# A change to a kernel

A Trainium2 kernel in raw Bass. Each change is traced through the code before it is run; then its result is given, and at the end why.

## The inputs

From the reference program:

~~~python
kernel_name = 'mk_vit_tower_d2_tok_img256_r4_e4b103'
~~~

The reference program's inputs, by name, type and shape:

~~~text
x: float32 [4, 3, 224, 224]
L0_tok_ln1_g: float32 [192]
L0_tok_ln1_b: float32 [192]
L0_tok_W1: float32 [192, 64]
L0_tok_b1: float32 [64]
L0_tok_ln2_g: float32 [64]
L0_tok_ln2_b: float32 [64]
L0_tok_Wp1: float32 [64, 64]
L0_tok_bp1: float32 [64]
L0_tok_lnp_g: float32 [64]
L0_tok_lnp_b: float32 [64]
L0_tok_Wp2: float32 [64, 64]
L0_tok_bp2: float32 [64]
L0_attn_wq: float32 [64, 64]
L0_attn_wk: float32 [64, 64]
L0_attn_wv: float32 [64, 64]
L0_attn_wa: float32 [64, 128]
L0_attn_wg: float32 [64, 64]
L0_attn_wo: float32 [64, 64]
L0_attn_gn_weight: float32 [64]
L0_attn_gn_bias: float32 [64]
L0_attn_bias: float32 [64]
L0_ffn_sW1: float32 [64, 64]
L0_ffn_sb1: float32 [64]
L0_ffn_sW2: float32 [64, 128]
L0_ffn_sb2: float32 [128]
L0_ffn_sW3: float32 [128, 64]
L0_ffn_sb3: float32 [64]
L0_ffn_eW1: float32 [4, 64, 128]
L0_ffn_eb1: float32 [4, 128]
L0_ffn_eW2: float32 [4, 128, 64]
L0_ffn_eb2: float32 [4, 64]
L0_ffn_eW3: float32 [4, 64, 64]
L0_ffn_eb3: float32 [4, 64]
L0_ffn_gW: float32 [64, 4]
L0_ffn_gb: float32 [4]
L1_attn_Q: float32 [8, 32, 64]
L1_attn_K: float32 [8, 32, 64]
L1_attn_VO: float32 [8, 64, 64]
L1_ffn_router_w: float32 [8, 64]
L1_ffn_w1: float32 [8, 64, 64]
L1_ffn_b1: float32 [8, 64]
L1_ffn_w2: float32 [8, 64, 64]
L1_ffn_b2: float32 [8, 64]
~~~

## The kernel

This version passes the check below. Parts that the changes do not touch are left out, as marked.

~~~python
from contextlib import ExitStack
import numpy as np
import concourse.bass as bass
from concourse import mybir
from concourse.alu_op_type import AluOpType as ALU
F32 = mybir.dt.float32
F32R = mybir.dt.float32r
ACT = mybir.ActivationFunctionType
AX = mybir.AxisListType
B, C, IMG, PS = 4, 3, 224, 8
NP = IMG // PS
TOK = NP * NP
HALF = TOK // 2
HCOL = NP // 2
D = 64
FEAT = C * PS * PS
KF = FEAT // 2
REP = 3
EPS = 1e-5
T = 112
NT = TOK // T
HEADS, R = 8, 32
HG = 4
NH = B * HEADS
TURN = 3
LEAD = 12
E0, E1 = 4, 8
GT = 98
NGT = HALF // GT
HROWS = 98
GROUPS = 7
class Tally:
    def __init__(self, start=0):
        self.n, self.reg = start, 0
    def one(self):
        self.n += 1
        return 1
    def now(self):
        return self.reg + self.n
    def next(self):
        return self.reg + self.n + 1
def repeat(engine, start, stop, per, body):
    before = {t: t.n for t in per}
    with engine.Fori(start, stop) as i:
        for t, k in per.items():
            t.reg = (i - start) * k if start else i * k
        body(i)
        for t, k in per.items():
            assert t.n - before[t] == k, (t.n - before[t], k)
    for t, k in per.items():
        t.n, t.reg = before[t] + k * (stop - start), 0
TABLE_A = [("ident", 128), ("center", 128), ("mean", 128), ("w1", 2 * D), ("wp1", 128), ("wp2", 128),
           ("wg", 128), ("wo", 128), ("sw1", 128), ("ew1", E0 * 2 * 128), ("ew2", E0 * D),
           ("ew3", E0 * 128), ("sw2", 2 * 128), ("sw3", D), ("gw", 2 * E0), ("eb3", 128),
           ("sel0", E0 * 128), ("gb", 2 * E0), ("idx0", E0),
           ("qk", 2 * 2 * 2 * 128), ("vo", HEADS * D), ("fold", D), ("e63", 1),
           ("ln1_g", 2), ("ln1_b", 2), ("b1", 1), ("ln2_g", 1), ("ln2_b", 1), ("bp1", 1),
           ("lnp_g", 1), ("lnp_b", 1), ("bp2", 1), ("gn_w", 1), ("gn_b", 1), ("abias", 1),
           ("sb1", 1), ("eb1", E0), ("sb2", 1), ("eb2", E0), ("sb3", 1)]
TABLE_B = [("ident", 128), ("center", 128), ("mean", 128), ("router", 2 * E1), ("mw1", E1 * 128),
           ("mw2", E1 * 128), ("mb2", 128), ("sel1", E1 * 128), ("idx1", E1), ("mb1", E1)]
def columns(table):
    at, out = 0, {}
    for name, n in table:
        out[name] = (at, at + n)
        at += n
    return out, at
COLS_A, WIDTH_A = columns(TABLE_A)
COLS_B, WIDTH_B = columns(TABLE_B)
def build(nc, x, table_a, table_b, out):
    ctx = ExitStack()
    with ctx:
        def sem(name):
            return ctx.enter_context(nc.semaphore(name))
        def sb(stack, name, shape, dt=F32):
            return stack.enter_context(nc.sbuf_tensor(name, shape, dt))
        wb = sb(ctx, "wb", [128, WIDTH_B])
        H = sb(ctx, "H", [128, B, HALF])
        xhat = sb(ctx, "xhat", [128, B, HALF])
        eps = sb(ctx, "eps", [128, 1])
        VB = sb(ctx, "VB", [128, HEADS, 2 * D + 2])
        XV = sb(ctx, "XV", [T, B, NT, D])
        reg1 = ExitStack()
        X = sb(reg1, "X", [T, C, PS, IMG])
        xn = sb(reg1, "xn", [T, 2, 4, FEAT])
        xT = sb(reg1, "xT", [KF, 2, 2, 4 * T])
        bst = sb(reg1, "bst", [T, 2, 4, 6])
        mv = sb(reg1, "mv", [T, 2, 4, 2])
        sd = sb(reg1, "sd", [T, 2, 4])
        ri = sb(reg1, "ri", [T, 2, 4])
        state = sb(reg1, "state", [128, B, HALF])
        act = sb(reg1, "act", [128, B, HALF])
        h1 = sb(reg1, "h1", [128, E0, 2, HALF])
        h2 = sb(reg1, "h2", [128, E0, HALF])
        s1 = sb(reg1, "s1", [128, HALF])
        s2 = sb(reg1, "s2", [128, 2, HALF])
        sel0r = sb(reg1, "sel0r", [96, E0, 128], F32R)
        woy = sb(reg1, "woy", [128, 128])
        ycol = sb(reg1, "ycol", [128, 1])
        gate0 = Gate(lambda n, shape, dt=F32: sb(reg1, n, shape, dt), E0)
        wT0 = sb(reg1, "wT0", [96, HALF], F32R)
        reg1.close()
        reg1 = ExitStack()
        QKH = sb(reg1, "QKH", [128, 2, B * 2, TOK], F32R)
        QKL = sb(reg1, "QKL", [128, 2, B * 2, TOK], F32R)
        reg2 = ExitStack()
        wa = sb(reg2, "wa", [128, WIDTH_A])
        sq = sb(reg2, "sq", [128, B, HALF])
        rs = sb(reg2, "rs", [128, B, HALF])
        XF = sb(reg2, "XF", [D, B, TOK])
# ... lines 111 to 116 left out
        PT = sb(reg2, "PT", [T, 2, TOK])
        CT = sb(reg2, "CT", [128, 4 * T])
# ... lines 119 to 124 left out
        OUT = sb(reg2, "OUT", [T, 2 * B, NT * D])
# ... lines 126 to 134 left out
        OT = sb(reg1, "OT", [T, 2, 4, 128])
        reg1.close()
        row_store = [nc.dram_tensor(f"row_store{n}", (2, TOK), F32, kind="Internal").ap() for n in range(4)]
        P = ctx.enter_context(nc.psum_tensor("P", [128, 8, 512], F32))
        def bank(n, w=HALF):
            return P[:, n, 0:w]
        def A(name, rows=128):
            lo, hi = COLS_A[name]
            return wa[0:rows, lo:hi]
        def Bt(name, rows=128):
            lo, hi = COLS_B[name]
            return wb[0:rows, lo:hi]
        def col(name, n=0, rows=128):
            lo = COLS_A[name][0] + n
            return wa[0:rows, lo:lo + 1]
        def square_buf(S):
            return sqm if S == 5 else sq
        def rstd_buf(S):
            return rsm if S == 5 else rs
        TOK2, POOL3, GATE, MOE0, ATT, MOE1 = range(6)
        pixels_in, wa_in, wb_in = sem("pixels_in"), sem("wa_in"), sem("wb_in")
# ... lines 156 to 160 left out
        vo_full, vb_ready = sem("vo_full"), sem("vb_ready")
        centred, squared, var_full, rstd_ready, normed = (sem("centred"), sem("squared"), sem("var_full"),
                                                          sem("rstd_ready"), sem("normed"))
        main_full, t1_ready, silu_ready, h0_ready = sem("main_full"), sem("t1_ready"), sem("silu_ready"), sem("h0_ready")
        h_ready = sem("h_ready")
        logits_full, expo_in, expo_out, gates_ready = (sem("logits_full"), sem("expo_in"), sem("expo_out"),
                                                       sem("gates_ready"))
        hid_full, hid_done = sem("hid_full"), sem("hid_done")
        wbc_full, wbc_done, moe_full = sem("wbc_full"), sem("wbc_done"), sem("moe_full")
        qk_full, qk_hi, qk_lo = sem("qk_full"), sem("qk_hi"), sem("qk_lo")
        xv_full, xv_done, slots_set = sem("xv_full"), sem("xv_done"), sem("slots_set")
        slot_in = [sem(f"slot_in{s}") for s in range(4)]
        mrow_in = [sem(f"mrow_in{s}") for s in range(4)]
        rows_out = sem("rows_out")
        max_full, max_done, mhl_ready = sem("max_full"), sem("max_done"), sem("mhl_ready")
        turn_full, turn_done = sem("turn_full"), sem("turn_done")
        st_full, exp_done, av_done, ctx_done = sem("st_full"), sem("exp_done"), sem("av_done"), sem("ctx_done")
        proj_full, proj_done = sem("proj_full"), sem("proj_done")
        sums, join_full = sem("sums"), sem("join_full")
        out_full, out_copied, stored = sem("out_full"), sem("out_copied"), [sem(f"stored{b}") for b in range(B)]
        block = ctx.enter_context(nc.Block())
        H_AFTER = {GATE: 0, MOE0: B, ATT: 2 * B, MOE1: 3 * B}
        def hid_index():
            index, n = {}, 0
            for b in range(B + 1):
                if b >= 1:
                    for e in range(E0):
                        index["l2", b - 1, e] = n
                        n += 1
                    for h in range(2):
                        index["s2", b - 1, h] = n
                        n += 1
                    index["wT", b - 1] = n
                    n += 1
                if b < B:
                    for e in range(E0):
                        for h in range(2):
                            index["l1", b, e, h] = n
                            n += 1
                    index["s1", b] = n
                    n += 1
            base = n
            for b in range(B + 1):
                if b >= 1:
                    index["wT1", b - 1] = n
                    n += 1
                if b < B:
                    for e in range(E1):
                        index["g1", b, e] = n
                        n += 1
            return index, base
        HID, HID1 = hid_index()
        @block.sync
        def _(sync):
            for b in range(B):
                sync.dma_start(X[NP * b:NP * (b + 1), :, :, :].rearrange("i c p w -> i c (p w)"),
                               x[b].rearrange("c (i p) w -> i c (p w)", p=PS)).then_inc(pixels_in, 16)
            sync.dma_start(wb[:, :], table_b).then_inc(wb_in, 16)
            for b in range(B):
                sync.wait_ge(normed, 4 * ATT + b + 1)
                for h in range(2):
                    sync.dma_start(XF[:, b, h * HALF:(h + 1) * HALF],
                                   xhat[h * D:(h + 1) * D, b, :]).then_inc(xf_in[b], 16)
            sync.wait_ge(slots_set, 1)
            def fill(i, b, group, s):
                rows = slice(s * R, (s + 1) * R)
                for dst, src in ((Qs[0:R, s, :], QKH[rows, 0, i, :]), (Qs[R:2 * R, s, :], QKH[rows, 0, i, :]),
                                 (Qs[2 * R:3 * R, s, :], QKL[rows, 0, i, :]),
                                 (Ks[0:R, s, :], QKH[rows, 1, i, :]), (Ks[R:2 * R, s, :], QKL[rows, 1, i, :]),
                                 (Ks[2 * R:3 * R, s, :], QKH[rows, 1, i, :])):
                    sync.dma_start(dst.bitcast(F32), src.bitcast(F32)).then_inc(slot_in[s], 16)
                sync.dma_start(XVs[:, s, :], XV[:, b, :, :].rearrange("p t d -> p (t d)")).then_inc(slot_in[s], 16)
                sync.dma_start(VBs[:, s, :], VB[:, group * 4 + s, :]).then_inc(slot_in[s], 16)
            def max_rows(i, s):
                sync.wait_ge(turn_done, 4 * i + s + 1)
                n = 4 * i + s
                sync.dma_start(row_store[s].rearrange("r (t c) -> (r t) c", c=T), mT[:, :].bitcast(F32)).then_inc(rows_out, 16)
                sync.wait_ge(rows_out, 16 * n + 16)
                sync.dma_start(Qs[96:98, s, :].bitcast(F32), row_store[s]).then_inc(mrow_in[s], 16)
            for s in range(4):
                fill(0, 0, 0, s)
            max_rows(0, 0)
            def heads(i, b, group):
                for s in range(4):
                    max_rows(i + (s == 3), (s + 1) % 4)
                    sync.wait_ge(proj_full, 4 * i + s + 1)
                    fill(i + 1, b, group, s)
            def image(b):
                heads(2 * b, b, 1)
                heads(2 * b + 1, b + 1, 0)
            repeat(sync, 0, B - 1, {}, image)
            heads(2 * B - 2, B - 1, 1)
            for s in range(1, 4):
                max_rows(2 * B - 1, s)
            rows = out.rearrange("b (k i j) d -> b k i j d", k=REP, i=NP)
            for b in range(B):
                sync.wait_ge(out_copied, 2 * (b + 1))
                for k in range(REP):
                    for h in range(2):
                        for jj in range(4):
                            nct = 4 if jj < 2 else 3
                            dst = rows[b, k, :, :, :][:, h * HCOL + jj:h * HCOL + min(jj + 4 * (nct - 1) + 1, HCOL):4, :]
                            sync.dma_start(dst, OT[jj * NP:(jj + 1) * NP, b % 2, 0:nct, h * D:(h + 1) * D]).then_inc(stored[b], 16)
            for b in range(B):
                sync.wait_ge(stored[b], 16 * REP * 8)
        @block.scalar
        def _(scalar):
            scalar.dma_start(wa[:, :], table_a).then_inc(wa_in, 16)
            steps = Tally()
            def deviations(g, p):
                scalar.wait_ge(stats_ready, g + 1)
                nc.scalar.activation(sd[:, p, :], mv[:, p, :, 1], ACT.Sqrt, bias=eps[0:T, :]).then_inc(sd_ready, 1)
            def turned_patches(g, p):
                scalar.wait_ge(turned, g + 1)
                for k in range(2):
                    nc.scalar.activation(xT[:, p, k, :], P[0:KF, 2 * p + k, 0:4 * T], ACT.Identity,
                                         bias=col("ln1_b", k, KF), scale=col("ln1_g", k, KF)).then_inc(xT_ready, 1)
            def tokens_out(g, p):
                scalar.wait_ge(patch_full, g + 1)
                nc.scalar.activation(
                    state.rearrange("p b (j i) -> p b j i", i=NP)[:, :, bass.ds(2 * g, 2), :].rearrange("p b j i -> p j b i"),
                    P[:, 4 + p, 0:2 * T].rearrange("p (j b i) -> p j b i", j=2, b=B), ACT.Identity,
                    bias=col("b1")).then_inc(t0_done, 1)
            scalar.wait_ge(eps_set, 1)
            scalar.wait_ge(wa_in, 16)
            deviations(0, 0)
            deviations(1, 1)
            turned_patches(0, 0)
            def cycle(g, p):
                deviations(g + 1, 1 - p)
                turned_patches(g, p)
                tokens_out(g - 1, 1 - p)
            def two(i):
                cycle(2 * i + 1, 1)
                cycle(2 * i + 2, 0)
            repeat(scalar, 0, 2, {}, two)
            cycle(5, 1)
            turned_patches(6, 0)
            tokens_out(5, 1)
            tokens_out(6, 0)
            def norm(S):
                for b in range(B):
                    scalar.wait_ge(centred, 4 * S + b + 1)
                    nc.scalar.activation(square_buf(S)[:, b, :], bank(b), ACT.Square).then_inc(squared, 1)
                for b in range(B):
                    scalar.wait_ge(var_full, 4 * S + b + 1)
                    nc.scalar.activation(rstd_buf(S)[:, b, :], bank(4 + b), ACT.Ln, bias=eps[:, :]).then_inc(act_step, steps.one())
                for b in range(B):
                    scalar.wait_ge(act_step, steps.now() - (B - 1 - b))
                    nc.scalar.activation(rstd_buf(S)[:, b, :], rstd_buf(S)[:, b, :], ACT.Exp, scale=-0.5).then_inc(rstd_ready, 1)
            norm(TOK2)
            for b in range(B):
                scalar.wait_ge(main_full, b + 1)
                nc.scalar.activation(state[:, b, :], bank(b), ACT.Identity, bias=col("bp1")).then_inc(t1_ready, 1)
            norm(POOL3)
            for b in range(B):
                scalar.wait_ge(normed, 4 * POOL3 + b + 1)
                nc.scalar.activation(act[:, b, :], xhat[:, b, :], ACT.Silu, bias=col("lnp_b"), scale=col("lnp_g"))\
                  .then_inc(silu_ready, 1)
            for b in range(B):
                scalar.wait_ge(main_full, B + b + 1)
                nc.scalar.activation(H[:, b, :], bank(b), ACT.Identity, bias=col("bp2")).then_inc(h0_ready, 1)
            norm(GATE)
            for b in range(B):
                scalar.wait_ge(main_full, 2 * B + b + 1)
                nc.scalar.activation(act[:, b, :], bank(b), ACT.Silu).then_inc(silu_ready, 1)
            norm(MOE0)
            def exponents(gate, n):
                src, dst = (gate.dif, gate.ex) if n == 0 else (gate.d21, gate.e21)
                nc.scalar.activation(dst, src, ACT.Exp).then_inc(expo_out, 1)
            def hidden(key, dst, func, bias=None, rows=128, width=HALF):
                k = HID[key]
                scalar.wait_ge(hid_full, k + 1)
                nc.scalar.activation(dst, P[0:rows, k % 4, 0:width], func, **({} if bias is None else dict(bias=bias)))\
                  .then_inc(hid_done, 1)
            for b in range(B + 1):
# ... lines 337 to 348 left out
                if b < B:
                    for e in range(E0):
                        for h in range(2):
                            hidden(("l1", b, e, h), h1[:, e, h, :], ACT.Relu, col("eb1", e))
                            if b == 0 and e == 0 and h == 0:
                                scalar.wait_ge(expo_in, 1)
                                exponents(gate0, 0)
# ... lines 356 to 367 left out
            def exp_tile(k, p, first):
                scalar.wait_ge(st_full, k + 1)
                if not first:
                    scalar.wait_ge(av_done, k - 1)
                nc.scalar.activation(PT[:, p, :].rearrange("p (c n) -> p c n", c=2), P[0:T, 2 + 2 * p:4 + 2 * p, 0:HALF],
                                     ACT.Exp, scale=float(D) ** -0.5).then_inc(exp_done, 1)
            def context_out(n, first):
                scalar.wait_ge(av_done, 7 * n + 7)
                if not first:
                    scalar.wait_ge(proj_full, n)
                nc.scalar.activation(CT[:, :], P[:, 6, 0:4 * T], ACT.Copy).then_inc(ctx_done, 1)
            def four_heads(i, first=False):
                for s in range(4):
                    for u in range(NT):
                        n, step = 4 * i + s, 7 * s + u
                        exp_tile(7 * n + u, step % 2, first and step < 2)
                        if u == 0 and not (first and s == 0):
                            context_out(n - 1, first and s == 1)
            four_heads(0, True)
            repeat(scalar, 1, 8, {}, four_heads)
            context_out(NH - 1, False)
            norm(MOE1)
            scalar.wait_ge(expo_in, 3)
# ... lines 391 to 407 left out
        def _(pool):
            def heads(i, first=False):
                for s in range(1, 4):
                    pool.wait_ge(proj_done, 4 * i + s + 1)
                    if not (first and s == 1):
                        pool.wait_ge(sums, 3 * i + s - 1)
                    nc.gpsimd.tensor_tensor(OUT[:, i, :], OUT[:, i, :], part[:, s % 2, :], ALU.add).then_inc(sums, 1)
            heads(0, True)
            repeat(pool, 1, 2 * B, {}, heads)
        @block.tensor
        def _(pe):
            def mm(dst, lhsT, rhs, start=True, stop=True, **more):
                return nc.tensor.matmul(dst, lhsT, rhs, start=start, stop=stop, **more)
            pe.wait_ge(wa_in, 16)
            for h in range(2):
                last = mm(P[h * D:(h + 1) * D, 7, 0:HEADS * D], A("fold", D), A("vo", D))
            last.then_inc(vo_full, 1)
            def turn(g, p):
                pe.wait_ge(xn_ready, g + 1)
                for q in range(4):
                    for k in range(2):
                        last = nc.tensor.transpose(P[0:KF, 2 * p + k, q * T:(q + 1) * T], xn[:, p, q, k * KF:(k + 1) * KF],
                                                   A("ident", T)[:, 0:T])
                last.then_inc(turned, 1)
            def project(g, p):
                pe.wait_ge(xT_ready, 2 * g + 2)
                w1 = A("w1", KF).rearrange("p (k d) -> p k d", k=2)
                for k in range(2):
                    for h in range(2):
                        last = mm(P[h * D:(h + 1) * D, 4 + p, 0:2 * T], w1[:, k, :], xT[:, p, k, 2 * T * h:2 * T * (h + 1)],
                                  k == 0, k == 1)
                last.then_inc(patch_full, 1)
            turn(0, 0)
            def two(i):
                turn(2 * i + 1, 1)
                project(2 * i, 0)
                turn(2 * i + 2, 0)
                project(2 * i + 1, 1)
            repeat(pe, 0, 3, {}, two)
            project(6, 0)
            def norm(S, src, source, count):
                for b in range(B):
                    pe.wait_ge(source, count(b))
                    mm(bank(b), Bt("center"), src[:, b, :]).then_inc(centred, 1)
                for b in range(B):
                    pe.wait_ge(squared, 4 * S + b + 1)
                    mm(bank(4 + b), Bt("mean"), square_buf(S)[:, b, :]).then_inc(var_full, 1)
# ... lines 455 to 473 left out
            def logits(weights, E, S):
                pe.wait_ge(normed, 4 * S + B)
                for b in range(B):
                    for ct in range(NGT):
                        at = (b * NGT + ct) * 2 * E
                        last = mm(P[0:GT, 4, at:at + 2 * E], xhat[:, b, ct * GT:(ct + 1) * GT], weights)
                last.then_inc(logits_full, 1)
            def bank_of(key, first):
                k = HID[key]
                if k - 4 >= first:
                    pe.wait_ge(hid_done, k - 3)
                return k % 4
            def gate_rows(key, wsp, b, first):
                n = bank_of(key, first)
                for ct in range(NGT):
                    last = nc.tensor.transpose(P[0:96, n, ct * GT:(ct + 1) * GT], wsp[:, b * NGT + ct, :].bitcast(F32),
                                               Bt("ident", GT)[:, 0:GT])
                last.then_inc(hid_full, 1)
# ... lines 492 to 495 left out
            def first_layer(b):
                for e in range(E0):
                    for h in range(2):
                        mm(bank(bank_of(("l1", b, e, h), 0)), ew1[:, e, h, :], xhat[:, b, :]).then_inc(hid_full, 1)
                mm(bank(bank_of(("s1", b), 0)), A("sw1"), xhat[:, b, :]).then_inc(hid_full, 1)
            def broadcast_gate(sel, rows, n):
                if n >= 2:
                    pe.wait_ge(wbc_done, n - 1)
                mm(bank(5 + n % 2), sel, rows).then_inc(wbc_full, 1)
# ... lines 505 to 518 left out
                gate_rows(("wT", b), gate0.wsp, b, 0)
                if b + 1 < B:
                    first_layer(b + 1)
                pe.wait_ge(hid_done, HID["wT", b] + 1)
                if b == 0:
                    pe.wait_ge(sel0_ready, 1)
                for e in range(2):
                    broadcast_gate(sel0r[:, e, :], wT0[:, :], E0 * b + e)
                if b >= 1:
                    pe.wait_ge(h_ready, B + b)
                mm(bank(7), A("eb3", 96), wT0[:, :].bitcast(F32), True, False, skip_group_check=True)
                for h in range(2):
                    mm(P[h * D:(h + 1) * D, 7, 0:HALF], A("sw3"), s2[:, h, :], False, False, skip_group_check=True)
                for e in range(E0):
                    if e + 2 < E0:
                        broadcast_gate(sel0r[:, e + 2, :], wT0[:, :], E0 * b + e + 2)
                    pe.wait_ge(wbc_done, E0 * b + e + 1)
                    last = mm(bank(7), ew3[:, e, :], h2[:, e, :], False, e == E0 - 1, skip_group_check=True)
                last.then_inc(moe_full, 1)
            norm(ATT, H, h_ready, lambda b: B + b + 1)
            qk = A("qk").rearrange("p (q g h n) -> p q g h n", q=2, g=2, h=2)
            for b in range(B):
                pe.wait_ge(normed, 4 * ATT + b + 1)
                for k in range(8):
                    if 8 * b + k >= 4:
                        pe.wait_ge(qk_lo, 8 * b + k - 3)
                    elif b == 0:
                        pe.wait_ge(normed, 4 * ATT + B)
                    mm(bank(k % 4), qk[:, k // 4, k // 2 % 2, k % 2, :], xhat[:, b, :]).then_inc(qk_full, 1)
                pe.wait_ge(xf_in[b], 32)
                for t in range(NT):
                    last = nc.tensor.transpose(P[0:T, 4 + b, t * D:(t + 1) * D], XF[:, b, t * T:(t + 1) * T],
                                               A("ident", D)[:, 0:D])
                last.then_inc(xv_full, 1)
            pe.wait_ge(xv_done, B)
            pe.wait_ge(qk_lo, 8 * B)
            def max_tile(i, s, t, c, first=False):
                if t == 0 and c == 0:
                    pe.wait_ge(slot_in[s], 128 * (i + 1))
                if not first:
                    pe.wait_ge(max_done, 14 * (4 * i + s) + 2 * t + c - 1)
                mm(P[0:T, c, 0:HALF], Qs[0:96, s, t * T:(t + 1) * T], Ks[0:96, s, c * HALF:(c + 1) * HALF]).then_inc(max_full, 1)
            def max_turn(i, s):
                pe.wait_ge(mhl_ready, 4 * i + s + 1)
                nc.tensor.transpose(P[0:2 * NT, 0, 0:T], mhl[:, :].bitcast(F32), Bt("ident", T)[:, 0:T]).then_inc(turn_full, 1)
            def score_tile(i, s, u, p, first):
                k = 7 * (4 * i + s) + u
                if u == 0:
                    pe.wait_ge(mrow_in[s], 16 * (i + 1))
                if not first:
                    pe.wait_ge(exp_done, k - 1)
                for c in range(2):
                    last = mm(P[0:T, 2 + 2 * p + c, 0:HALF], Ks[:, s, u * T:(u + 1) * T], Qs[:, s, c * HALF:(c + 1) * HALF])
                last.then_inc(st_full, 1)
            def context_tile(i, s, u, p, first):
                n = 4 * i + s
                if u == 0:
                    if not first:
                        pe.wait_ge(ctx_done, n)
                pe.wait_ge(exp_done, 7 * n + u + 1)
                tiles = PT[:, p, :].rearrange("p (t c) -> p t c", c=T)
                xv = XVs[:, s, u * D:(u + 1) * D]
                mm(P[0:D, 6, 0:4 * T], xv, tiles[:, 0:7:2, :], u == 0, u == NT - 1)
                mm(P[D:128, 6, 0:3 * T], xv, tiles[:, 1:6:2, :], u == 0, u == NT - 1).then_inc(av_done, 1)
            def head_out(i, s, first):
                n = 4 * i + s
                pe.wait_ge(ctx_done, n + 1)
                if not first:
                    pe.wait_ge(proj_done, n)
                for k in range(4):
                    w = 2 * D + 2 if k < 3 else D + 1
                    last = mm(P[0:T, 7, k * 130:k * 130 + w], CT[:, k * T:(k + 1) * T], VBs[:, s, 0:w])
                last.then_inc(proj_full, 1)
            def four_heads(i, first=False, final=False):
                for s in range(4):
                    for u in range(NT):
                        step = 7 * s + u
                        ahead = step + LEAD
                        more = not (final and ahead >= 28)
                        tile = (i + ahead // 28, ahead // 7 % 4, ahead % 7)
                        score_tile(i, s, u, step % 2, first and step < 2)
                        if u == TURN and not (final and s == 3):
                            pe.wait_ge(max_done, 14 * (4 * i + s + 1) + 14 + 2 * (not (final and s == 2)) - 1)
                            max_turn(i + (s == 3), (s + 1) % 4)
                            pe.wait_ge(turn_done, 4 * i + s + 2)
                        if more:
                            max_tile(*tile, 0)
                        if not (first and step == 0):
                            before = step - 1
                            context_tile(i if before >= 0 else i - 1, before // 7 % 4, before % 7, before % 2,
                                         first and before < 7)
                        if u == 2 and not (first and s == 0):
                            head_out(i if s else i - 1, (s - 1) % 4, first and s == 1)
                        if more:
                            max_tile(*tile, 1)
            for j in range(LEAD):
                if j == 9:
                    pe.wait_ge(max_done, 2 * 9 - 1)
                    max_turn(0, 0)
                    pe.wait_ge(turn_done, 1)
                for c in range(2):
                    max_tile(0, j // 7, j % 7, c, j == 0)
            four_heads(0, first=True)
            repeat(pe, 1, 7, {}, four_heads)
            four_heads(7, final=True)
            context_tile(7, 3, 6, 1, False)
            head_out(7, 3, False)
            pe.wait_ge(sums, 3 * 2 * B)
            ident = Bt("ident", T)
            for b in range(B):
                for t in range(NT):
                    lo, hi = t * T, (t + 1) * T
                    pieces = []
                    if lo < HALF:
                        pieces.append((0, lo, min(hi, HALF), 0))
                    if hi > HALF:
                        pieces.append((1, max(lo, HALF) - HALF, hi - HALF, max(lo, HALF) - lo))
                    for h, c0, c1, skip in pieces:
                        for group in range(2):
                            last = mm(P[h * D:(h + 1) * D, b, c0:c1], OUT[:, 2 * b + group, t * D:(t + 1) * D],
                                      ident[:, skip:skip + c1 - c0], group == 0, group == 1)
                last.then_inc(join_full, 1)
            norm(MOE1, H, h_ready, lambda b: 2 * B + b + 1)
            logits(Bt("router"), E1, MOE1)
            mw1 = Bt("mw1").rearrange("p (e n) -> p e n", e=E1)
            mw2 = Bt("mw2").rearrange("p (e n) -> p e n", e=E1)
            def hidden_layer(b):
                for e in range(E1):
                    mm(bank(bank_of(("g1", b, e), HID1)), mw1[:, e, :], xhat[:, b, :]).then_inc(hid_full, 1)
            hidden_layer(0)
            for b in range(B):
                if b == 0:
                    pe.wait_ge(gates_ready, 2)
                    pe.wait_ge(sel1_ready, 1)
                gate_rows(("wT1", b), gate1.wsp, b, HID1)
                if b + 1 < B:
                    hidden_layer(b + 1)
                pe.wait_ge(hid_done, HID["wT1", b] + 1)
                rows = wT1[:, b % 2, :]
                at = B * E0 + E1 * b
                for e in range(2):
                    broadcast_gate(sel1r[:, e, :], rows, at + e)
                if b >= 1:
                    pe.wait_ge(h_ready, 3 * B + b)
                mm(bank(7), Bt("mb2", 96), rows.bitcast(F32), True, False)
                for e in range(E1):
                    if e + 2 < E1:
                        broadcast_gate(sel1r[:, e + 2, :], rows, at + e + 2)
                    pe.wait_ge(wbc_done, at + e + 1)
                    last = mm(bank(7), mw2[:, e, :], g1[:, b % 2, e, :], False, e == E1 - 1)
                last.then_inc(moe_full, 1)
            for b in range(B):
                pe.wait_ge(h_ready, 3 * B + b + 1)
                if b >= 2:
                    pe.wait_ge(out_copied, 2 * (b - 1))
                if b == 0:
                    pe.wait_ge(gates_ready, 2)
                for ct in range(4):
                    w = T if ct < 3 else HALF - 3 * T
                    last = nc.tensor.transpose(P[0:w, 4 + b % 2, ct * 128:(ct + 1) * 128], H[:, b, ct * T:ct * T + w],
                                               Bt("ident"))
                last.then_inc(out_full, 1)
        @block.vector
        def _(vector):
            steps = Tally()
            def own():
                vector.wait_ge(vec_step, steps.now())
            nc.vector.memset(eps[:, :], EPS).then_inc(eps_set, 1)
            nc.vector.memset(VB[:, :, :], 0.0).then_inc(vec_step, steps.one())
            nc.vector.memset(XV[:, :, :, :], 1.0)
            def pixels(g, q):
                return X.rearrange("p c r w -> p (c r) w")[:, :, bass.ds((q // 2 * HCOL + 2 * g + q % 2) * PS, PS)]
            def stats(g, p):
                for q in range(4):
                    nc.vector.bn_stats(bst[:, p, q, :], pixels(g, q)).then_inc(vec_step, steps.one())
            def moments(g, p):
                for q in range(4):
                    last = nc.vector.bn_aggr(mv[:, p, q, :], bst[:, p, q, :])
                last.then_inc(stats_ready, 1)
            def apply(g, p):
                vector.wait_ge(sd_ready, g + 1)
                nc.vector.reciprocal(ri[:, p, :], sd[:, p, :]).then_inc(vec_step, steps.one())
                own()
                for q in range(4):
                    last = nc.vector.tensor_scalar(xn[:, p, q, :].rearrange("p (r w) -> p r w", w=PS), pixels(g, q),
                                                   mv[:, p, q, 0:1], ri[:, p, q:q + 1], ALU.subtract, ALU.mult)
                last.then_inc(xn_ready, 1)
# ... lines 706 to 712 left out
            def cycle(g, p):
                stats(g + 1, 1 - p)
                apply(g, p)
                moments(g + 1, 1 - p)
            def two(i):
                cycle(2 * i + 1, 1)
                cycle(2 * i + 2, 0)
# ... lines 720 to 733 left out
            def norm(S):
                for b in range(B):
                    vector.wait_ge(rstd_ready, 4 * S + b + 1)
                    ins = nc.vector.tensor_tensor(xhat[:, b, :], bank(b), rstd_buf(S)[:, b, :], ALU.mult)
                    if S == TOK2:
                        ins.then_inc(vec_step, steps.one())
                        own()
                        ins = nc.vector.tensor_scalar(xhat[:, b, :], xhat[:, b, :], col("ln2_g"), col("ln2_b"), ALU.mult, ALU.add)
                    ins.then_inc(normed, 1)
# ... lines 743 to 750 left out
            def tt(o, a, b_, op):
                nc.vector.tensor_tensor(o, a, b_, op).then_inc(vec_step, steps.one())
                own()
            def reduce(o, a, op):
                nc.vector.tensor_reduce(o, a, AX.X, op).then_inc(vec_step, steps.one())
                own()
            def gating(gate, E, bias, idx, pair_softmax, asked):
                N = B * NGT * 2
                wide = [GT, N, E]
                def over(r):
                    return r.unsqueeze(2).broadcast_to(wide)
                vector.wait_ge(logits_full, asked["logits"])
                lg = P[0:GT, 4, 0:N * E].rearrange("p (n e) -> p n e", e=E)
                if bias is not None:
                    tt(gate.a[:, :, :], lg, bias.unsqueeze(1).broadcast_to(wide), ALU.add)
                    lg = gate.a[:, :, :]
# ... lines 767 to 787 left out
                if pair_softmax:
# ... lines 789 to 792 left out
                    nc.vector.reciprocal(gate.v1[:, :], gate.m[:, :]).then_inc(vec_step, steps.one())
                    own()
                    tt(gate.v2[:, :], gate.e21, gate.v1[:, :], ALU.mult)
                else:
                    tt(gate.m[:, :], gate.v1[:, :], gate.v2[:, :], ALU.add)
                    nc.vector.tensor_scalar(gate.m[:, :], gate.m[:, :], 1e-12, None, ALU.max).then_inc(vec_step, steps.one())
                    own()
                    nc.vector.reciprocal(gate.m[:, :], gate.m[:, :]).then_inc(vec_step, steps.one())
                    own()
                    tt(gate.v1[:, :], gate.v1[:, :], gate.m[:, :], ALU.mult)
                    tt(gate.v2[:, :], gate.v2[:, :], gate.m[:, :], ALU.mult)
                tt(gate.s1[:, :, :], gate.s1[:, :, :], over(gate.v1[:, :]), ALU.mult)
                tt(gate.s2[:, :, :], gate.s2[:, :, :], over(gate.v2[:, :]), ALU.mult)
                tt(gate.p[:, :, :], gate.s1[:, :, :], gate.s2[:, :, :], ALU.add)
                w = gate.p.rearrange("p (n h) e -> p n (h e)", h=2)
                hi, lo = gate.wsp[:, :, 0:2 * E], gate.wsp[:, :, 32:32 + 2 * E]
                nc.vector.tensor_copy(hi, w).then_inc(vec_step, steps.one())
                own()
                nc.vector.tensor_tensor(lo, w, hi.bitcast(F32), ALU.subtract).then_inc(gates_ready, 1)
            nc.vector.memset(gate0.wsp[:, :, :].bitcast(F32), 0.0).then_inc(vec_step, steps.one())
            own()
            gating(gate0, E0, A("gb", GT)[:, 0:E0], A("idx0", GT), True, {"logits": 1, "exp": 1})
            def times_gate(n, buf):
                vector.wait_ge(wbc_full, n + 1)
                nc.vector.tensor_tensor(buf, bank(5 + n % 2), buf, ALU.mult).then_inc(wbc_done, 1)
            for b in range(B):
                for e in range(E0):
                    times_gate(E0 * b + e, h2[:, e, :])
                vector.wait_ge(moe_full, b + 1)
                nc.vector.scalar_tensor_tensor(H[:, b, :], bank(7), col("sb3"), H[:, b, :], ALU.add, ALU.add)\
                  .then_inc(h_ready, 1)
            norm(ATT)
            for n in range(8 * B):
                b, k = n // 8, n % 8
                cols = (slice(None), k // 4, 2 * b + k // 2 % 2, slice(k % 2 * HALF, (k % 2 + 1) * HALF))
                vector.wait_ge(qk_hi, n + 1)
                nc.vector.tensor_tensor(QKL[cols], bank(k % 4), QKH[cols].bitcast(F32), ALU.subtract).then_inc(qk_lo, 1)
            vector.wait_ge(xv_done, B)
            nc.vector.memset(P[D:128, 6, 3 * T:4 * T], 0.0)
            nc.vector.memset(Ks[96:98, :, :].bitcast(F32), 1.0).then_inc(slots_set, 1)
            def row_max(i, s, t, c):
                vector.wait_ge(max_full, 14 * (4 * i + s) + 2 * t + c + 1)
                nc.vector.tensor_reduce(mx[:, c, t:t + 1], bank(c)[0:T, :], AX.X, ALU.max).then_inc(max_done, 1)
            def minus_max(i, s):
                vector.wait_ge(max_done, 14 * (4 * i + s) + 14)
                nc.vector.tensor_tensor(mxf[:, :], mx[:, 0, :], mx[:, 1, :], ALU.max).then_inc(vec_step, steps.one())
                own()
                nc.vector.tensor_scalar(mhl[:, 0:NT], mxf[:, :], -1.0, None, ALU.mult).then_inc(vec_step, steps.one())
                own()
                nc.vector.scalar_tensor_tensor(mhl[:, NT:2 * NT], mxf[:, :], -1.0, mhl[:, 0:NT].bitcast(F32),
                                               ALU.mult, ALU.subtract).then_inc(mhl_ready, 1)
            def max_rows(i, s):
                vector.wait_ge(turn_full, 4 * i + s + 1)
                nc.vector.tensor_copy(mT[:, :], P[0:2 * NT, 0, 0:T]).then_inc(turn_done, 1)
            def divide(i, s):
                n = 4 * i + s
                vector.wait_ge(proj_full, n + 1)
                got = P[0:T, 7, 0:NT * (D + 1)].rearrange("p (t d) -> p t d", d=D + 1)
                nc.vector.reciprocal(zi[:, :], got[:, :, D]).then_inc(vec_step, steps.one())
                own()
                over = zi[:, :].unsqueeze(2).broadcast_to([T, NT, D])
                dst = OUT[:, i, :] if s == 0 else part[:, s % 2, :]
                if s == 3:
                    vector.wait_ge(sums, 3 * i + 1)
                elif s and not (isinstance(i, int) and i == 0):
                    vector.wait_ge(sums, 3 * i - (s == 2))
                nc.vector.tensor_tensor(dst.rearrange("p (t d) -> p t d", d=D), got[:, :, 0:D], over, ALU.mult)\
                  .then_inc(proj_done, 1)
            def four_heads(i, first=False, final=False):
                for s in range(4):
                    for u in range(NT):
                        ahead = 7 * s + u + LEAD
                        more = not (final and ahead >= 28)
                        tile = (i + ahead // 28, ahead // 7 % 4, ahead % 7)
                        if u == TURN and not (final and s == 3):
                            max_rows(i + (s == 3), (s + 1) % 4)
                        if more:
                            row_max(*tile, 0)
                        if u == 3 and not (first and s == 0):
                            divide(i if s else i - 1, (s - 1) % 4)
                        if more:
                            row_max(*tile, 1)
                            if u == 1:
                                minus_max(i + ahead // 28, ahead // 7 % 4)
            for j in range(LEAD):
                if j == 7:
                    minus_max(0, 0)
                if j == 9:
                    max_rows(0, 0)
                for c in range(2):
                    row_max(0, j // 7, j % 7, c)
            four_heads(0, first=True)
            repeat(vector, 1, 7, {steps: 4 * 3}, four_heads)
            four_heads(7, final=True)
            divide(7, 3)
            for b in range(B):
                vector.wait_ge(join_full, b + 1)
                nc.vector.tensor_tensor(H[:, b, :], bank(b), H[:, b, :], ALU.add).then_inc(h_ready, 1)
            nc.vector.tensor_copy(sel1r[:, :, :], Bt("sel1", 96).rearrange("p (e n) -> p e n", e=E1)).then_inc(sel1_ready, 1)
            nc.vector.memset(gate1.wsp[:, :, :].bitcast(F32), 0.0).then_inc(vec_step, steps.one())
            own()
            norm(MOE1)
            gating(gate1, E1, None, Bt("idx1", GT), False, {"logits": 2, "exp": 3})
            for b in range(B):
                for e in range(E1):
                    times_gate(B * E0 + E1 * b + e, g1[:, b % 2, e, :])
                vector.wait_ge(moe_full, B + b + 1)
                tt(xhat[:, b, :], bank(7), xhat[:, b, :], ALU.add)
                nc.vector.tensor_tensor(H[:, b, :], xhat[:, b, :], H[:, b, :], ALU.add).then_inc(h_ready, 1)
class Gate:
    def __init__(self, tile, E):
        N = B * NGT * 2
        wide = {n: tile(f"gate{E}_{n}", [GT, N, E]) for n in ("a", "dif", "ex", "p", "s1", "s2")}
        flat = {n: tile(f"gate{E}_{n}", [GT, N]) for n in ("m", "v1", "v2", "d21", "e21")}
        self.a, self.p, self.s1, self.s2 = wide["a"], wide["p"], wide["s1"], wide["s2"]
        self.dif, self.ex = wide["dif"][:, :, :], wide["ex"][:, :, :]
        self.m, self.v1, self.v2 = flat["m"], flat["v1"], flat["v2"]
        self.d21, self.e21 = flat["d21"][:, :], flat["e21"][:, :]
        self.wsp = tile(f"gate{E}_wsp", [GT, B * NGT, 96], F32R)
def kernel(**inputs):
    import concourse.bacc as bacc
    from concourse.bass_utils import run_bass_kernel_spmd as run
    a = {k: np.asarray(v) for k, v in inputs.items()}
    tok = {k[7:]: v for k, v in a.items() if k.startswith("L0_tok_")}
    gate = {k[8:]: v for k, v in a.items() if k.startswith("L0_attn_")}
    moe0 = {k[7:]: v for k, v in a.items() if k.startswith("L0_ffn_")}
    moe1 = {k[7:]: v for k, v in a.items() if k.startswith("L1_ffn_")}
    def table(cols, width, blocks):
        t = np.zeros((128, width), np.float32)
        for name, value in blocks.items():
            lo, hi = cols[name]
            t[0:value.shape[0], lo:hi] = value.reshape(value.shape[0], hi - lo)
        return t
    def diag(w):
        m = np.zeros((128, 2 * w.shape[1]), np.float32)
        m[0:D, 0:w.shape[1]] = w
        m[D:128, w.shape[1]:] = w
        return m
    def side(w):
        m = np.zeros((128, 2, w.shape[1]), np.float32)
        m[0:D, 0] = w
        m[D:128, 1] = w
        return m
    def twice(v):
        return np.concatenate([v, v]).reshape(128, 1)
    def features(v):
        v = v.reshape(PS * PS, C, -1).transpose(1, 0, 2).reshape(2, KF, -1)
        return v.transpose(1, 0, 2)
    def selectors(E):
        m = np.zeros((96, E, 128), np.float32)
        for e in range(E):
            for h in range(2):
                m[h * E + e, e, h * D:(h + 1) * D] = 1
                m[32 + h * E + e, e, h * D:(h + 1) * D] = 1
        return m
    def gate_biases(v):
        E = v.shape[0]
        m = np.zeros((96, 128), np.float32)
        for h in range(2):
            for r in (0, 32):
                m[r + h * E:r + (h + 1) * E, h * D:(h + 1) * D] = v
        return m
    fold = np.eye(D, dtype=np.float32)
    fold[D - 1, :] = -1
    fold[:, D - 1] = 0
    e63 = np.zeros((128, 1), np.float32)
    e63[[D - 1, 127]] = 1
    eye = np.eye(128, dtype=np.float32)
    ones = np.full((D, D), 1.0 / D, np.float32)
    qk = np.stack([np.stack([side(w[4 * g:4 * g + 4].reshape(4 * R, D).T) for g in range(2)], 1)
                   for w in (a["L1_attn_Q"], a["L1_attn_K"])], 1)
    common = {"ident": eye, "center": diag(np.eye(D, dtype=np.float32) - ones), "mean": diag(ones)}
    table_a = table(COLS_A, WIDTH_A, common | {
# ... lines 966 to 970 left out
        "sel0": selectors(E0), "gb": np.tile(moe0["gb"], (128, 2)),
        "idx0": np.tile(np.arange(E0, 0, -1, dtype=np.float32), (128, 1)),
# ... lines 973 to 979 left out
    table_b = table(COLS_B, WIDTH_B, common | {
        "router": diag(moe1["router_w"].T), "mw1": np.stack([diag(moe1["w1"][e]) for e in range(E1)], 1),
        "mw2": np.stack([diag(moe1["w2"][e]) for e in range(E1)], 1), "mb2": gate_biases(moe1["b2"]),
        "sel1": selectors(E1), "idx1": np.tile(np.arange(E1, 0, -1, dtype=np.float32), (128, 1)),
# ... lines 984 to 986 left out
    aps = [nc.dram_tensor(n, v.shape, F32, kind="ExternalInput").ap() for n, v in arrays.items()]
    result = nc.dram_tensor("out", (B, REP * TOK, D), F32, kind="ExternalOutput").ap()
# ... lines 989 to 992 left out
~~~

## The check

Each version is built for the chip and then run in the instruction-level simulator with its race detector on. The run must end, and the outputs must be finite and agree with the reference within bounds. A version can fail by a data race, a semaphore race, a deadlock, NaN or inf, wrong values, a read of memory that it has not written, or a refusal by the build. The simulator fills memory that was never written with NaN and refuses most reads of bytes that still belong to an earlier tile.

## Change 1, to the kernel above

~~~diff
--- before.py
+++ after.py
@@ -22,8 +22,8 @@
 HEADS, R = 8, 32
 HG = 4
 NH = B * HEADS
-TURN = 3
-LEAD = 12
+TURN = 0
+LEAD = 15
 E0, E1 = 4, 8
 GT = 98
 NGT = HALF // GT
@@ -240,9 +240,10 @@
             for s in range(4):
                 fill(0, 0, 0, s)
             max_rows(0, 0)
+            max_rows(0, 1)
             def heads(i, b, group):
                 for s in range(4):
-                    max_rows(i + (s == 3), (s + 1) % 4)
+                    max_rows(i + (s >= 2), (s + 2) % 4)
                     sync.wait_ge(proj_full, 4 * i + s + 1)
                     fill(i + 1, b, group, s)
             def image(b):
@@ -250,7 +251,7 @@
                 heads(2 * b + 1, b + 1, 0)
             repeat(sync, 0, B - 1, {}, image)
             heads(2 * B - 2, B - 1, 1)
-            for s in range(1, 4):
+            for s in range(2, 4):
                 max_rows(2 * B - 1, s)
             rows = out.rearrange("b (k i j) d -> b k i j d", k=REP, i=NP)
             for b in range(B):
@@ -598,7 +599,7 @@
                         tile = (i + ahead // 28, ahead // 7 % 4, ahead % 7)
                         score_tile(i, s, u, step % 2, first and step < 2)
                         if u == TURN and not (final and s == 3):
-                            pe.wait_ge(max_done, 14 * (4 * i + s + 1) + 14 + 2 * (not (final and s == 2)) - 1)
+                            pe.wait_ge(max_done, 14 * (4 * i + s) + 2 * (TURN + LEAD) - 1 if more else 14 * NH - 1)
                             max_turn(i + (s == 3), (s + 1) % 4)
                             pe.wait_ge(turn_done, 4 * i + s + 2)
                         if more:
@@ -612,10 +613,10 @@
                         if more:
                             max_tile(*tile, 1)
             for j in range(LEAD):
-                if j == 9:
-                    pe.wait_ge(max_done, 2 * 9 - 1)
-                    max_turn(0, 0)
-                    pe.wait_ge(turn_done, 1)
+                if j in (8, 14):
+                    pe.wait_ge(max_done, 2 * j - 1)
+                    max_turn(0, j // 7 - 1)
+                    pe.wait_ge(turn_done, j // 7)
                 for c in range(2):
                     max_tile(0, j // 7, j % 7, c, j == 0)
             four_heads(0, first=True)
@@ -872,12 +873,12 @@
                             divide(i if s else i - 1, (s - 1) % 4)
                         if more:
                             row_max(*tile, 1)
-                            if u == 1:
+                            if ahead % 7 == 6:
                                 minus_max(i + ahead // 28, ahead // 7 % 4)
             for j in range(LEAD):
-                if j == 7:
-                    minus_max(0, 0)
-                if j == 9:
+                if j in (7, 14):
+                    minus_max(0, j // 7 - 1)
+                if j == 8:
                     max_rows(0, 0)
                 for c in range(2):
                     row_max(0, j // 7, j % 7, c)
~~~

### Trace

1. The diff, in order.
- Constants: `TURN` 3 to 0, `LEAD` 12 to 15. They set the turn position and the max-tile lookahead, in banks 0 and 1.
- `sync`: an added `max_rows(0, 1)`. In `heads` the rows move to head s+2. The tail starts at s=2. Touches `mT`, `row_store`, `Qs[96:98]`, `rows_out`, `mrow_in`, `turn_done`.
- PE `four_heads`: the `max_done` threshold before `max_turn`.
- PE prologue: turns at j=8 and j=14 with waits on `max_done`, `mhl_ready`, `turn_done`; writes bank 0.
- Vector `four_heads`: `minus_max` when `ahead % 7 == 6`; touches `mx`, `mxf`, `mhl`.
- Vector prologue: `minus_max` at j=7 and j=14, `max_rows(0, 0)` at j=8.

2. PE prologue, j=0..7. `max_tile(0, j // 7, j % 7, c, j == 0)` waits, except for j=0, on `max_done` >= 2j+c-1 and increments `max_full`. For j=1, c=0 the wait is for 1, met by the vector's `row_max` of j=0, c=0. At j=7 the head becomes s=1 and `slot_in[1]` >= 128 is needed. `fill(0, 0, 0, s)` issues six copies plus `XVs` and `VBs`, 8*16=128, and sync fills all four slots before its first `max_rows`. That wait is met.

3. Vector at j=7: `minus_max(0, 0)` waits `max_done` >= 14, which its own fourteen reductions for j=0..6 supply. Does the next `row_max` overwrite `mx` while it is still read? The first `tensor_tensor` into `mxf` is followed by `own()`, so the reads of `mx` have finished. `mhl_ready` becomes 1. Then j=7 raises `max_done` to 16, fed by `max_full` 15 and 16. PE tiles for j=7 need `max_done` 13 and 14, both available. This closes.

4. PE at j=8: `pe.wait_ge(max_done, 2 * j - 1)` is 15. The fifteenth reduction is j=7, c=0, the last reader of bank 0. `max_turn(0, 0)` waits `mhl_ready` >= 1 and transposes into bank 0, while the vector may still read bank 1 for j=7, c=1; those are different banks. `turn_full` becomes 1. The PE waits `turn_done` >= 1.
The vector at j=8 runs `max_rows(0, 0)` before `row_max`; it waits `turn_full` >= 1, copies bank 0 to `mT`, and sets `turn_done` to 1. Only afterwards does it want `max_full` 17. Both sides place the turn at the same j, so this exchange works. The bank is also free for the next max tile, since the copy has signalled.

5. Sync after that: `max_rows(0, 0)` waits `turn_done` >= 1, stores `mT`, waits `rows_out` >= 16 and reads the row back into `Qs`. The new `max_rows(0, 1)` waits `turn_done` >= 2. Sync increments nothing that could supply it.

6. j=8..13 on PE and vector: these raise `max_full` and `max_done` to 28. The last PE tile, j=13, c=1, waits `max_done` >= 26, which is supplied by j=12.

7. j=14 on the PE, in code order:
`pe.wait_ge(max_done, 2 * j - 1)`: 27, supplied by j=13, c=0.
`max_turn(0, j // 7 - 1)` is `max_turn(0, 1)`: waits `mhl_ready` >= 2.
`pe.wait_ge(turn_done, j // 7)`: `turn_done` >= 2.
Only then come the tiles j=14, c=0 and c=1, which would raise `max_full` to 29 and 30.

8. j=14 on the vector. `if j in (7, 14)` gives `minus_max(0, 1)`. It waits `max_done` >= 28, met, and brings `mhl_ready` to 2. Could it overwrite `mhl` under the first transpose? The vector had waited `turn_full` >= 1 at j=8, so that read is complete. The PE then performs its transpose and `turn_full` becomes 2.
Next, `if j == 8: max_rows(0, 0)` is false at j=14. The vector proceeds to `row_max(0, 2, 0, 0)`, whose wait is `max_full` >= 14*2+0+0+1 = 29.

9. Who can raise `turn_done` to 2? In the printed code the only increment is the `tensor_copy` in the vector's `max_rows`. The next call is `max_rows(i + (s == 3), (s + 1) % 4)` in `four_heads(0, first=True)` at s=0, u=0, namely (0,1). The vector reaches it only after both j=14 reductions. Those need `max_full` 29 and 30, from PE tiles behind the `turn_done` >= 2 wait. Thus PE holds for the vector at `turn_done` 1, and the vector holds for PE at `max_full` 28.

10. Could a queue pass its own wait? The skill's PSUM page allows only LDWEIGHTS to be pulled ahead on TensorE; MATMULs start and complete in program order. VectorE is strict FIFO. The Trainium skill's hang page names an unsatisfiable set of waits as a usual cause of a kernel-level hang. Neither the j=14 matmul nor the later copy can run early.

11. Do the other engines break the cycle? The scalar engine in `four_heads` waits `st_full`, which the PE produces after its prologue. Pool waits `proj_done`. Sync waits `turn_done` >= 2. All three are downstream of the same two stopped engines.

12. Remaining places. In `four_heads` with s=0, u=TURN=0, the PE again calls `max_turn(0, 1)` and waits `turn_done` >= 2. Together with the prologue's j=14 call, that is two turns of head 1, with `turn_full` reaching 3 for two heads. The vector makes only one copy for head 1, so the counts would run one apart even past the prologue.
The sync order asks for head 2 at s=0 (`turn_done` >= 3), supplied by the s=1, u=0 turn before the head 0 `head_out` at s=1, u=2. That order is consistent.
The vector's `minus_max` at `ahead % 7 == 6` gives u=5 for LEAD 15 (20 % 7 = 6), finishing head 2 during s=0, ahead of the s=1, u=0 turn. The main-loop threshold for i=0, s=0 is 2*15-1 = 29, the last reader of bank 0 in tile 14. Both fit.

13. Does another fault come sooner? Up to the stop, banks 0 and 1, `mx`, `mhl` and `mT` were ordered by the lines in steps 3 to 8. No shape, dtype or allocation changes, so the printed lines give no reason for a build refusal on space or operands. The left-out lines hold no part of these prologues.

14. Weighing: the cycle at j=14 involves fixed counts, holds on every schedule and is met before the first score tile. The doubled turn for head 1 lies behind it. The forecast is that the run will stop with the PE waiting on `turn_done` 2 and the vector on `max_full` 29.

Verdict before the run: it deadlocks (chance of passing: 2 in 100).

### Result

The version deadlocked.

~~~text
DeadlockException: Deadlock detected!
simulate(): machine quiescent with 20 timeline(s) still parked — deadlock:
  core 0 I-1025: parked on SemWait { wait: SyncWait { sync_type: semaphore, id: 161, ant_name: Some("st_full"), wait_mode: sem_ge_imm, wait_value: Some(1), wait_reg: None }, receive_overhead_ns: 8 }
  core 0 I-107: parked on SemWait { wait: SyncWait { sync_type: semaphore, id: 160, ant_name: Some("turn_done"), wait_mode: sem_ge_imm, wait_value: Some(2), wait_reg: None }, receive_overhead_ns: 0 }
  core 0 I-1423: parked on SemWait { wait: SyncWait { sync_type: semaphore, id: 166, ant_name: Some("proj_done"), wait_mode: sem_ge_imm, wait_value: Some(2), wait_reg: None }, receive_overhead_ns: 35 }
  core 0 I-2090: parked on SemWait { wait: SyncWait { sync_type: semaphore, id: 160, ant_name: Some("turn_done"), wait_mode: sem_ge_imm, wait_value: Some(2), wait_reg: None }, receive_overhead_ns: 12 }
  core 0 I-4100: parked on SemWait { wait: SyncWait { sync_type: semaphore, id: 156, ant_name: Some("max_full"), wait_mode: sem_ge_imm, wait_value: Some(29), wait_reg: None }, receive_overhead_ns: 7 }
[cut]
~~~

## Trying a fix

Step 9 of the trace found this fault. In the message, I-107 and I-2090 are parked on `turn_done` 2, I-4100 on `max_full` 29, with `st_full` 1 and `proj_done` 2 downstream; the rest is cut. The prologue's extra head 1 turn must go, since `four_heads` already makes it.

~~~diff
--- before.py
+++ after.py
@@ -614,8 +614,8 @@
                             max_tile(*tile, 1)
             for j in range(LEAD):
-                if j in (8, 14):
+                if j == 8:
                     pe.wait_ge(max_done, 2 * j - 1)
-                    max_turn(0, j // 7 - 1)
-                    pe.wait_ge(turn_done, j // 7)
+                    max_turn(0, 0)
+                    pe.wait_ge(turn_done, 1)
                 for c in range(2):
                     max_tile(0, j // 7, j % 7, c, j == 0)
~~~

The PE now issues tile 14 without waiting on `turn_done` 2, and both engines take head 1's turn at s=0, u=0, one turn per head. There `score_tile` has waited on `mrow_in[0]`, so head 0's store has read `mT` before the next copy. The new exposure is the 15-tile lead: at u=6 a max tile wants the slot of the previous head, refilled after its `proj_full` at u=2. The thresholds 29 and 14*NH-1 recount correctly, so the risk is small. Chance of passing: 92 in 100.

The patched version passed the check.

The run confirms that one turn per head, with head 1's at s=0, u=0 on both engines, ends the deadlock and gives right values; the patched version was not run on a chip. The patch cures the fault and adds no wait. It gives up the prologue turn of head 1, while the lead of 15 and the turn at u=0 stay. Serving j=14 on the vector instead would also mean removing the main loop's duplicate and protecting `mT`.

## Why change 1 failed

The rule is that a wait cannot be met by an increment that lies, in program order, behind work waiting on it. It comes from the code's own counts. Before the change, the single prologue turn stood at j=9 on both engines, and head 1's was left to `four_heads`, where both sides take it at `TURN`. A chip would hang too: the skill's pages give MATMULs in program order and VectorE as strict FIFO, and name unsatisfiable waits as a cause of hangs (not run).

The trace in hindsight. The forecast was right, by the real cause. Step 9 decided it, on the counts of steps 7 and 8. The result bears out step 11: the other engines are parked as well. The doubled turn of step 12 belongs to the same prologue branch. The patched version does not have it, since `if j == 8:` leaves one turn for each head.

To carry over. When a change moves a handshake in software-pipelined prologues, list for each engine the trip at which it requests and the trip at which it serves each turn, up to the first trip of the main loop. A request served only after work that sits behind its own wait is a deadlock.
